# A change to a kernel

A Trainium2 kernel in Tile for eight cores. Each change is traced through the code before it is run; then its result is given, and at the end why.

## The inputs

From the reference program:

~~~python
kernel_name = 'mk_conv_preact_d1_conv_nchw512_bfe97b'
~~~

The reference program's inputs, by name, type and shape, before any split over the cores:

~~~text
x: bfloat16 [32, 512, 64, 64]
L0_conv_conv1_w: bfloat16 [128, 512]
L0_conv_bn1_g: bfloat16 [128]
L0_conv_bn1_b: bfloat16 [128]
L0_conv_bn1_m: bfloat16 [128]
L0_conv_bn1_v: bfloat16 [128]
L0_conv_q_w: bfloat16 [64, 128]
L0_conv_bnq_g: bfloat16 [64]
L0_conv_bnq_b: bfloat16 [64]
L0_conv_bnq_m: bfloat16 [64]
L0_conv_bnq_v: bfloat16 [64]
L0_conv_k_w: bfloat16 [16, 128]
L0_conv_v_w: bfloat16 [32, 128]
L0_conv_bnv_g: bfloat16 [32]
L0_conv_bnv_b: bfloat16 [32]
L0_conv_bnv_m: bfloat16 [32]
L0_conv_bnv_v: bfloat16 [32]
L0_conv_emb: bfloat16 [16, 15, 15]
L0_conv_bn2_g: bfloat16 [128]
L0_conv_bn2_b: bfloat16 [128]
L0_conv_bn2_m: bfloat16 [128]
L0_conv_bn2_v: bfloat16 [128]
L0_conv_conv3_w: bfloat16 [512, 128]
L0_conv_bn3_g: bfloat16 [512]
L0_conv_bn3_b: bfloat16 [512]
L0_conv_bn3_m: bfloat16 [512]
L0_conv_bn3_v: bfloat16 [512]
~~~

## The kernel

This version passes the check below.

~~~python
import numpy as np
import ml_dtypes
from contextlib import ExitStack
from concourse import mybir, bass
from concourse.libnrt import PhysicalAddress, get_dma_mask_from_physical, logical_to_physical_core_id
BF = mybir.dt.bfloat16
F32 = mybir.dt.float32
I32 = mybir.dt.int32
ET = mybir.EngineType
AF = mybir.ActivationFunctionType
OP = mybir.AluOpType
AX = mybir.AxisListType
NARMS = 128
EPS = 1e-5
NB = 4
NC = 8
BASE = (20, 42, 64, 86)
def input_shard_spec():
    return {"x": (("core_a", "core_b", "hbm"), None, None, None)}
def _consts():
    ident = np.eye(128, dtype=np.float32)
    mask = np.zeros((128, 8), np.float32)
    for p in range(128):
        mask[p, p // 16] = 1
    sel = np.zeros((128, 8, 128), np.float32)
    for yp in range(2):
        for xb in range(8):
            for i in range(22):
                x = 8 * xb - 7 + i
                if 0 <= x < 64:
                    sel[yp * 64 + x, xb, 20 + 22 * yp + i] = 1
                    sel[yp * 64 + x, xb, 64 + 22 * yp + i] = 1
    Z = np.zeros((128, 221), np.float32)
    for p in range(16):
        Z[p, 93 + p] = 1
    bd = np.zeros((128, 128), np.float32)
    for p in range(128):
        bd[p, (p // 16) * 16:(p // 16) * 16 + 16] = 1 / 16
    q = np.arange(128)
    r16 = (q[:, None] % 16 == q[None, :] % 16).astype(np.float32)
    r32 = (q[:, None] % 32 == q[None, :] % 32).astype(np.float32)
    hq = (q[:, None] // 16 == np.arange(4)[None, :]).astype(np.float32)
    h2 = (q[:, None] // 32 == np.arange(4)[None, :]).astype(np.float32)
    ones = np.ones((128, 128), np.float32)
    b = np.concatenate([ident, mask, sel.reshape(128, 1024), Z], axis=1)
    f = np.concatenate([bd, r16, r32, ones, ident[:, :32], hq, h2], axis=1)
    return b, f
def kernel(tc, ins, outs):
    with tc.manual_schedule(engines={ET.PE, ET.Activation, ET.DVE}):
        _body(tc, ins, outs)
def _body(tc, ins, outs):
    nc = tc.nc
    out = outs[0]
    P = "L0_conv_"
    x = ins["x"]
    V, S, T, G = nc.vector, nc.scalar, nc.tensor, nc.gpsimd
    cb_np, cf_np = _consts()
    cb_d = nc.inline_tensor(cb_np.astype(ml_dtypes.bfloat16))
    cf_d = nc.inline_tensor(cf_np)
    NG = NB * NC
    XB = 15
    with ExitStack() as es:
        pool = lambda name, bufs: es.enter_context(tc.sbuf_pool(name=name, bufs=bufs))
        const = pool("const", 1)
        xp = pool("xp", XB)
        h1p = pool("h1p", 10)
        w2p = pool("w2p", 2)
        w1p = pool("w1p", 1)
        sm = pool("sm", 2)
        obp = pool("obp", 3)
        rxp = pool("rxp", 2)
        pp = es.enter_context(tc.psum_pool(name="pp", bufs=4))
        pa = es.enter_context(tc.psum_pool(name="pa", bufs=1))
        def ps():
            return pp.tile([128, 512], F32, name="ps")
        X = {}
        def load_x(k, eng):
            b, c = divmod(k, NC)
            t = xp.tile([128, 4, 512], BF, name="x")
            eng.dma_start(out=t[:], in_=x[b, :, 8 * c:8 * c + 8, :].rearrange("(m p) h w -> p m (h w)", p=128))
            X[b, c] = t
        cb = const.tile([128, cb_np.shape[1]], BF, name="cb")
        cf = const.tile([128, cf_np.shape[1]], F32, name="cf")
        w1raw = const.tile([128, 512], BF, name="w1raw")
        w3raw = const.tile([128, 4, 128], BF, name="w3raw")
        qraw = const.tile([64, 128], BF, name="qraw")
        kraw = const.tile([16, 128], BF, name="kraw")
        vraw = const.tile([32, 128], BF, name="vraw")
        eraw = const.tile([16, 225], BF, name="eraw")
        par = const.tile([128, 4, 8], BF, name="par")
        V.memset(par[:], 1.0)
        load_x(0, nc.sync)
        S.dma_start(out=cb[:], in_=cb_d[:, :])
        load_x(1, nc.sync)
        S.dma_start(out=w1raw[:], in_=ins[P + "conv1_w"][:, :])
        S.dma_start(out=eraw[:], in_=ins[P + "emb"].rearrange("k a b -> k (a b)"))
        load_x(2, nc.sync)
        load_x(3, nc.sync)
        S.dma_start(out=cf[:], in_=cf_d[:, :])
        for k in range(4, NC):
            load_x(k, nc.sync)
        def col(ap, n):
            return ap.rearrange("(m p) -> p m", p=n)
        for i, k in enumerate("gbmv"):
            G.dma_start(out=par[:, i, 0:1], in_=col(ins[P + "bn1_" + k], 128))
        for i, k in enumerate("gbmv"):
            G.dma_start(out=par[0:32, i, 7:8], in_=col(ins[P + "bnv_" + k], 32))
        G.dma_start(out=kraw[:], in_=ins[P + "k_w"][:, :])
        G.dma_start(out=vraw[:], in_=ins[P + "v_w"][:, :])
        G.dma_start(out=qraw[:], in_=ins[P + "q_w"][:, :])
        for i, k in enumerate("gbmv"):
            G.dma_start(out=par[0:64, i, 6:7], in_=col(ins[P + "bnq_" + k], 64))
        for i, k in enumerate("gbmv"):
            G.dma_start(out=par[:, i, 5:6], in_=col(ins[P + "bn2_" + k], 128))
        for i, k in enumerate("gbmv"):
            G.dma_start(out=par[:, i, 1:5], in_=col(ins[P + "bn3_" + k], 128))
        nc.sync.dma_start(out=w3raw[:], in_=ins[P + "conv3_w"].rearrange("(m p) c -> p m c", p=128))
        identb = cb[:, 0:128]
        mask = cb[:, 128:136]
        sel = cb[:, 136:1160].rearrange("p (a m) -> p a m", a=8)
        Z = cb[:, 1160:1381]
        bdiag, r16, r32, ones = (cf[:, i * 128:(i + 1) * 128] for i in range(4))
        id32, hq, h2 = cf[:, 512:544], cf[:, 544:548], cf[:, 548:552]
        def rsqrt(y, v, t):
            V.tensor_scalar(y.bitcast(I32), v.bitcast(I32), 1, None, OP.arith_shift_right)
            V.tensor_scalar(y.bitcast(I32), y.bitcast(I32), -1, 0x5F3759DF, OP.mult, OP.add)
            for _ in range(3):
                V.scalar_tensor_tensor(t, y, -0.5, y, OP.mult, OP.mult)
                V.tensor_tensor(t, t, v, OP.mult)
                V.scalar_tensor_tensor(y, t, 1.5, y, OP.add, OP.mult)
        scale = const.tile([128, 8], F32, name="scale")
        shift = const.tile([128, 8], F32, name="shift")
        ptmp = const.tile([128, 8], F32, name="ptmp")
        pvar = const.tile([128, 8], F32, name="pvar")
        w1T = const.tile([128, 4, 128], BF, name="w1T")
        kvw = const.tile([128, 48], BF, name="kvw")
        qrep = const.tile([128, 4, 8, 16], BF, name="qrep")
        dv = const.tile([32, 32], F32, name="dv")
        rq = const.tile([64, 4], F32, name="rq")
        rb = const.tile([128, 8], F32, name="rb")
        vshift = const.tile([128, 32], F32, name="vshift")
        qshift = const.tile([128, 4], F32, name="qshift")
        bn2 = const.tile([128, 8], F32, name="bn2")
        w3T = const.tile([128, 4, 128], BF, name="w3T")
        embX = const.tile([16, 17, 16], BF, name="embX")
        TT = const.tile([128, 2, 4, 8, 16], BF, name="TT")
        s1, b1 = scale[:, 0:1], shift[:, 0:1]
        def params(c0, c1):
            c = slice(c0, c1)
            V.tensor_scalar(pvar[:, c], par[:, 3, c], EPS, None, OP.add)
            rsqrt(scale[:, c], pvar[:, c], ptmp[:, c])
            V.tensor_tensor(scale[:, c], scale[:, c], par[:, 0, c], OP.mult)
            V.tensor_tensor(ptmp[:, c], scale[:, c], par[:, 2, c], OP.mult)
            V.tensor_tensor(shift[:, c], par[:, 1, c], ptmp[:, c], OP.subtract)
        def setup_w1():
            p = ps()
            for m in range(4):
                T.matmul(p[:, m * 128:(m + 1) * 128], w1raw[:, m * 128:(m + 1) * 128], identb, start=True, stop=True)
            S.copy(w1T[:].rearrange("p a b -> p (a b)"), p[:])
        def setup_v():
            V.tensor_scalar(vraw[:], vraw[:], scale[0:32, 7:8], None, OP.mult)
            V.tensor_scalar(dv[:], id32[0:32], shift[0:32, 7:8], None, OP.mult)
            p = ps()
            T.matmul(p[:, 0:16], kraw[:], identb[0:16, 0:16], start=True, stop=True)
            T.matmul(p[:, 16:48], vraw[:], identb[0:32, 0:32], start=True, stop=True)
            T.matmul(p[:, 64:96], ones[0:32, :], dv[:], start=True, stop=True)
            S.copy(kvw[:], p[:, 0:48])
            S.copy(vshift[:], p[:, 64:96])
        def setup_q():
            V.tensor_scalar(qraw[:], qraw[:], scale[0:64, 6:7], None, OP.mult)
            V.tensor_scalar(rq[:], hq[0:64], shift[0:64, 6:7], None, OP.mult)
            p = ps()
            T.matmul(p[:, 0:64], qraw[:], identb[0:64, 0:64], start=True, stop=True)
            T.matmul(p[:, 64:68], r16[0:64, :], rq[:], start=True, stop=True)
            S.copy(qrep[:], p[:, 0:64].rearrange("p (h k) -> p h k", h=4).unsqueeze(2).to_broadcast([128, 4, 8, 16]))
            S.copy(qshift[:], p[:, 64:68])
        def setup_23():
            V.tensor_scalar(rb[:, 0:4], h2, scale[:, 5:6], None, OP.mult)
            V.tensor_scalar(rb[:, 4:8], h2, shift[:, 5:6], None, OP.mult)
            for m in range(4):
                V.tensor_scalar(w3raw[:, m], w3raw[:, m], scale[:, 1 + m:2 + m], None, OP.mult)
            p = ps()
            T.matmul(p[:, 0:8], r32, rb[:], start=True, stop=True)
            S.copy(bn2[:], p[:, 0:8])
            p = ps()
            for m in range(4):
                T.matmul(p[:, m * 128:(m + 1) * 128], w3raw[:, m], identb, start=True, stop=True)
            S.copy(w3T[:].rearrange("p a b -> p (a b)"), p[:])
        def setup_T():
            p = ps()
            for dy in range(15):
                T.matmul(p[0:15, dy * 16:(dy + 1) * 16], eraw[:, dy * 15:(dy + 1) * 15], identb[0:16, 0:16], start=True, stop=True)
            S.copy(embX[0:15, 1:16, :].rearrange("p a b -> p (a b)"), p[0:15, 0:240])
            for s in range(2):
                p = ps()
                p4 = p[:].rearrange("p (x j k) -> p x j k", x=8, j=4)
                for px in range(8):
                    for d in range(4):
                        st = 93 - BASE[d] - px
                        T.matmul(p4[:, px], Z[0:15, st:st + 128], embX[0:15, d + s:d + s + 13:4, :], start=(d == 0), stop=False)
                    T.matmul(p4[:, px, 0], Z[0:16, 93:221], identb[0:16, 0:16], start=False, stop=True)
                S.copy(TT[:, s].rearrange("p j x k -> p x j k"), p4)
        ST = {}
        def stats(b, c, ms=range(4)):
            if c == 0:
                ST[b] = sm.tile([128, 4, 8, 6], F32, name="st")
            for m in ms:
                V.bn_stats(ST[b][:, m, c], X[b, c][:, m])
        A = {}
        def group(b, acc=None):
            mv = sm.tile([128, 4, 2], F32, name="mv")
            nm = 4 if acc is None else 3
            for m in range(nm):
                V.bn_aggr(mv[:, m], ST[b][:, m].rearrange("p a b -> p (a b)"))
            sq = sm.tile([128, 4], F32, name="sq")
            V.tensor_tensor(sq[:, :nm], mv[:, :nm, 0], mv[:, :nm, 0], OP.mult)
            V.tensor_tensor(mv[:, :nm, 1], mv[:, :nm, 1], sq[:, :nm], OP.add)
            if acc is not None:
                V.tensor_reduce(mv[:, 3], acc[:], AX.X, OP.add)
                V.tensor_scalar(mv[:, 3], mv[:, 3], 1.0 / 4096, None, OP.mult)
            p = ps()
            T.matmul(p[:, 0:8], bdiag, mv[:].rearrange("p a b -> p (a b)"), start=True, stop=True)
            gm = sm.tile([128, 4, 2], F32, name="gm")
            V.tensor_copy(gm[:].rearrange("p a b -> p (a b)"), p[:, 0:8])
            V.tensor_tensor(sq[:], gm[:, :, 0], gm[:, :, 0], OP.mult)
            var = sm.tile([128, 4], F32, name="var")
            V.tensor_tensor(var[:], gm[:, :, 1], sq[:], OP.subtract)
            V.tensor_scalar(var[:], var[:], 0.0, EPS, OP.max, OP.add)
            rs = sm.tile([128, 4], F32, name="rs")
            rsqrt(rs[:], var[:], sq[:])
            w1s = sm.tile([128, 4, 128], BF, name="w1s")
            for m in range(4):
                V.tensor_scalar(w1s[:, m], w1T[:, m], rs[:, m:m + 1], None, OP.mult)
            mhl = sm.tile([128, 4, 2], BF, name="mhl")
            V.tensor_copy(mhl[:, :, 0], gm[:, :, 0])
            V.tensor_tensor(mhl[:, :, 1], gm[:, :, 0], mhl[:, :, 0], OP.subtract)
            p = ps()
            for m in range(4):
                T.matmul(p[:, 0:2], w1s[:, m], mhl[:, m], start=(m == 0), stop=(m == 3))
            bias = sm.tile([128, 1], F32, name="bias")
            V.tensor_reduce(bias[:], p[:, 0:2], AX.X, OP.add)
            V.tensor_tensor(bias[:], bias[:], s1, OP.mult)
            V.tensor_tensor(bias[:], b1, bias[:], OP.subtract)
            r1 = sm.tile([128, 4], F32, name="r1")
            V.tensor_scalar(r1[:], rs[:], 1.0, None, OP.add)
            vT = sm.tile([128, 40, 32], BF, name="vT")
            V.memset(vT[:, 0:4], 0.0)
            V.memset(vT[:, 36:40], 0.0)
            A[b] = dict(w1s=w1s, bias=bias, r1=r1, gm=gm, rs=rs, vT=vT, kT=w1p.tile([128, 32, 16], BF, name="kT"))
        def bias3(b):
            b3 = sm.tile([128, 4], F32, name="b3")
            V.tensor_tensor(b3[:], A[b]["gm"][:, :, 0], A[b]["rs"][:], OP.mult)
            V.tensor_tensor(b3[:], shift[:, 1:5], b3[:], OP.subtract)
            A[b]["b3"] = b3
        H = {}
        def conv1(b, c):
            a = A[b]
            p = ps()
            for m in range(4):
                T.matmul(p[:], a["w1s"][:, m], X[b, c][:, m], start=(m == 0), stop=(m == 3))
            h = h1p.tile([128, 512], BF, name="h1")
            S.activation(h[:], p[:], AF.Relu, bias=a["bias"][:], scale=s1)
            H[b, c] = h
        def kv(b, c2, p=None):
            a = A[b]
            p = ps() if p is None else p
            p3 = p[:, 0:384].rearrange("p (a f) -> p a f", a=8)
            for j in range(8):
                T.matmul(p3[:, j], H[b, 2 * c2 + j // 4][:, (j % 4) * 128:(j % 4 + 1) * 128], kvw[:], start=True, stop=True)
            V.tensor_tensor(a["vT"][:, 4 + 8 * c2:12 + 8 * c2], p3[:, :, 16:48], vshift[:].unsqueeze(1).to_broadcast([128, 8, 32]), OP.add)
            mx = sm.tile([128, 8], F32, name="mx")
            V.tensor_reduce(mx[:], p3[:, :, 0:16], AX.X, OP.max)
            e = sm.tile([128, 8, 16], F32, name="e")
            V.tensor_tensor(e[:], p3[:, :, 0:16], mx[:].unsqueeze(2).to_broadcast([128, 8, 16]), OP.subtract)
            S.activation(e[:], e[:], AF.Exp)
            return e, mx, c2
        def kv2(b, t):
            e, mx, c2 = t
            V.tensor_reduce(mx[:], e[:], AX.X, OP.add)
            V.reciprocal(mx[:], mx[:])
            V.tensor_tensor(A[b]["kT"][:, 8 * c2:8 * c2 + 8], e[:], mx[:].unsqueeze(2).to_broadcast([128, 8, 16]), OP.mult)
        def cl(b, p=None):
            a = A[b]
            p = ps() if p is None else p
            for j in range(32):
                T.matmul(p[0:16, 0:32], a["kT"][:, j], a["vT"][:, j + 4], start=(j == 0), stop=(j == 31))
            c = sm.tile([16, 32], BF, name="cl")
            V.tensor_copy(c[:], p[0:16, 0:32])
            a["cl"] = c
        VW = w1p.tile([128, 8, 39, 32], BF, name="VW")
        WN = (16, 16, 7)
        def vw(b, piece, xbs=range(8), both=False):
            a = A[b]
            w0, n = 16 * piece, WN[piece]
            for xb in xbs:
                p = ps()
                T.matmul(p[0:64, 0:n * 32], sel[:, xb, 0:64], a["vT"][:, w0:w0 + n].rearrange("p a b -> p (a b)"), start=True, stop=True, tile_position=(0, 0))
                T.matmul(p[64:128, 0:n * 32], sel[:, xb, 64:128], a["vT"][:, w0 + 1:w0 + 1 + n].rearrange("p a b -> p (a b)"), start=True, stop=True, tile_position=(0, 64))
                dst = VW[:, xb, w0:w0 + n].rearrange("p a b -> p (a b)")
                if both and xb % 2:
                    V.tensor_copy(dst, p[:, 0:n * 32])
                else:
                    S.copy(dst, p[:, 0:n * 32])
        def vwc(b, piece):
            w0 = 16 * piece
            n = min(WN[piece], 33 - w0)
            V.tensor_copy(VW[0:16, :, w0:w0 + n], A[b]["cl"][:].unsqueeze(1).unsqueeze(1).to_broadcast([16, 8, n, 32]))
        QB, PO, AP, HA = {}, {}, {}, {}
        def q_mm(g):
            h = H.pop(divmod(g, NC))
            hv = h[:].rearrange("p (u s a x) -> p s a u x", u=4, s=2, a=8)
            qbd = w2p.tile([128, 64, 4, 8], BF, name="qbd")
            for hd in range(4):
                p = ps()
                for s in range(2):
                    T.matmul(p[:, s * 256:(s + 1) * 256], qrep[:, hd].rearrange("p a b -> p (a b)"), hv[:, s], start=True, stop=True)
                V.scalar_tensor_tensor(qbd[:, :, hd, :], p[:].rearrange("p (g x) -> p g x", x=8), qshift[:, hd:hd + 1],
                                       mask.unsqueeze(1).to_broadcast([128, 64, 8]), OP.add, OP.mult)
            QB[g] = qbd
        def pos_part(g, s, xh, p, js):
            for j in js:
                i0 = 4 * (g % NC) + 2 * j + s
                T.matmul(p[:], TT[:, s, j].rearrange("p a b -> p (a b)"),
                         VW[:, xh * 4:xh * 4 + 4, i0:i0 + 4, :].rearrange("p a b c -> p a (b c)"), start=(j == 1), stop=(j == 0))
        def pos_mm(g):
            pos = w2p.tile([128, 2, 8, 128], BF, name="pos")
            for s in range(2):
                for xh in range(2):
                    p = ps()
                    pos_part(g, s, xh, p, (1, 2, 3, 0))
                    S.copy(pos[:, s, xh * 4:xh * 4 + 4].rearrange("p a b -> p (a b)"), p[:])
            PO[g] = pos
        def apply_mm(g):
            if g % 2 == 0:
                AP[g // 2] = pa.tile([128, 2, 16, 2, 4, 8], F32, name="ap")
            ap = AP[g // 2]
            pos, qbd = PO.pop(g), QB.pop(g)
            for q in range(16):
                for t in range(2):
                    T.matmul(ap[64 * t:64 * t + 64, g % 2, q].rearrange("p a b c -> p (a b c)"), pos[:, q // 8, q % 8, 64 * t:64 * t + 64],
                             qbd[:, q * 4 + 2 * t:q * 4 + 2 * t + 2].rearrange("p a b c -> p (a b c)"), start=True, stop=True, tile_position=(0, 64 * t))
        def ha_evac(k):
            ap = AP.pop(k)
            ha = w2p.tile([128, 2, 512], BF, name="ha")
            hav = ha[:].rearrange("p c (u g x) -> p c u g x", u=4, x=8)
            for hd in range(4):
                for u in range(4):
                    r = slice(32 * u, 32 * u + 32)
                    S.activation(hav[32 * hd:32 * hd + 32, :, u], ap[r, :, :, u % 2, hd, :], AF.Relu,
                                 bias=bn2[r, 4 + hd:5 + hd], scale=bn2[r, hd:hd + 1])
            HA[k] = ha
        def ha_one(g):
            ap = AP[g // 2]
            h = g % 2
            if h == 0:
                HA[g // 2] = w2p.tile([128, 2, 512], BF, name="ha")
            ha = HA[g // 2]
            hav = ha[:, h].rearrange("p (u g x) -> p u g x", u=4, x=8)
            for u in range(4):
                r = slice(32 * u, 32 * u + 32)
                for hd in (0, 1):
                    S.activation(hav[32 * hd:32 * hd + 32, u], ap[r, h, :, u % 2, hd, :], AF.Relu,
                                 bias=bn2[r, 4 + hd:5 + hd], scale=bn2[r, hd:hd + 1])
                for hd in (2, 3):
                    V.tensor_scalar(hav[32 * hd:32 * hd + 32, u], ap[r, h, :, u % 2, hd, :],
                                    bn2[r, hd:hd + 1], bn2[r, 4 + hd:5 + hd], OP.mult, OP.add)
            V.tensor_scalar(ha[64:128, h], ha[64:128, h], 0.0, None, OP.max)
        OB = {}
        def c3_mm(g):
            b, c = divmod(g, NC)
            a = A[b]
            xt = X[b, c]
            ob = obp.tile([128, 4, 512], BF, name="ob")
            tts = []
            for m in range(4):
                V.tensor_scalar(ob[:, m], xt[:, m], a["r1"][:, m:m + 1], a["b3"][:, m:m + 1], OP.mult, OP.add)
            for h in range(2):
                tt = w2p.tile([128, 2, 512], BF, name="tt")
                for m in range(2):
                    p = ps()
                    T.matmul(p[:], w3T[:, 2 * h + m], HA[g // 2][:, g % 2], start=True, stop=True)
                    S.copy(tt[:, m], p[:])
                tts.append(tt)
            OB[g] = (ob, tts)
        def c3_fin(g):
            ob, tts = OB[g]
            xt = X[divmod(g, NC)]
            for h in range(2):
                sl = slice(2 * h, 2 * h + 2)
                V.tensor_tensor(ob[:, sl], tts[h][:], ob[:, sl], OP.add)
                V.tensor_tensor(ob[:, sl], ob[:, sl], xt[:, sl], OP.max)
        def send(g):
            b, c = divmod(g, NC)
            ob, _ = OB.pop(g)
            rx = rxp.tile([128, 7, 4, 512], BF, name="rx")
            def dst(r):
                return out[4 * r + b, :, 8 * c:8 * c + 8, :].rearrange("(m p) h w -> p m (h w)", p=128)
            with tc.collective(replica_groups=[list(range(8))], shared_outs=[rx[:]], sems=2) as cc:
                passed = cc.remote_sem_update_broadcast(cc.sems[1]).ins
                for arm in tc.SwitchCoreId([ET.Pool, ET.SP], n=NARMS):
                    rank = arm.logical % 8
                    base = arm.logical - rank
                    if rank == 0:
                        nc.sync.dma_start(out=dst(0), in_=ob[:])
                        cc.wait_inc(cc.sems[0], 56, acquire=[rx[:]])
                        for r in range(1, 8):
                            nc.sync.dma_start(out=dst(r), in_=rx[:, r - 1])
                    else:
                        t = logical_to_physical_core_id(base, arm.node_id_4 & 1, trn_type="TRN2")
                        lanes = get_dma_mask_from_physical(arm.pa.phys, t)
                        to = PhysicalAddress.from_phys(t)
                        mk = sum(1 << i for i in [i for i in range(16) if lanes >> i & 1][:8])
                        cc.remote_dma(rx[:, rank - 1], ob[:], remote_sem=cc.sems[0], pid=to.pnc, routing_id=to.rid, dma_engine_mask=mk)
                cc.wait_inc(cc.sems[1], passed.remote_sem_inc(), acquire=[rx[:]])
        def phase_a(b):
            t = []
            for c in range(NC):
                conv1(b, c)
                if c % 2 == 0 and c:
                    t.append(kv(b, c // 2 - 1))
                if c % 2 == 1 and c > 1:
                    kv2(b, t[c // 2 - 1])
                if c == 7:
                    vw(b, 0, range(0, 4))
            t.append(kv(b, 3))
            vw(b, 0, range(4, 8))
            kv2(b, t[3])
            cl(b)
            vwc(b, 0)
        acc = const.tile([128, 2, 8], F32, name="acc")
        V.memset(embX[:], 0.0)
        S.copy(ptmp[:], par[:, 0, :])
        for c in range(NC):
            stats(0, c, range(3))
            if c == 5:
                params(0, 8)
                setup_v()
                setup_q()
            junk = w2p.tile([128, 2, 512], BF, name="tt")
            S.activation(junk[:, 0], X[0, c][:, 3], AF.Copy, accum_out=acc[:, 0, c:c + 1])
            S.activation(junk[:, 1], X[0, c][:, 3], AF.Square, accum_out=acc[:, 1, c:c + 1])
            if c == 0:
                setup_w1()
            if c == 1:
                setup_T()
        group(0, acc)
        scr = pa.tile([128, 4, 512], F32, name="ap")
        conv1(0, 0)
        conv1(0, 1)
        conv1(0, 2)
        t0 = kv(0, 0)
        conv1(0, 3)
        conv1(0, 4)
        t1 = kv(0, 1)
        kv2(0, t0)
        conv1(0, 5)
        vw(0, 0, range(0, 3), both=True)
        kv2(0, t1)
        conv1(0, 6)
        t2 = kv(0, 2, scr[:, 0])
        vw(0, 0, range(3, 6), both=True)
        conv1(0, 7)
        kv2(0, t2)
        vw(0, 0, range(6, 8), both=True)
        t3 = kv(0, 3, scr[:, 1])
        setup_23()
        kv2(0, t3)
        q_mm(0)
        pos0 = w2p.tile([128, 2, 8, 128], BF, name="pos")
        pb = [ps() for _ in range(4)]
        for i in range(4):
            pos_part(0, i // 2, i % 2, pb[i], (1, 2, 3))
        cl(0, scr[:, 2])
        vwc(0, 0)
        for i in range(4):
            pos_part(0, i // 2, i % 2, pb[i], (0,))
            if i % 2:
                V.tensor_copy(pos0[:, i // 2, 4:8].rearrange("p a b -> p (a b)"), pb[i][:])
            else:
                S.copy(pos0[:, i // 2, 0:4].rearrange("p a b -> p (a b)"), pb[i][:])
        PO[0] = pos0
        bias3(0)
        apply_mm(0)
        ha_one(0)
        c3_mm(0)
        c3_fin(0)
        for k in range(NC, XB):
            load_x(k, nc.sync)
        send(0)
        q_mm(1)
        pos_mm(1)
        apply_mm(1)
        ha_one(1)
        c3_mm(1)
        c3_fin(1)
        load_x(XB, S)
        send(1)
        AP.pop(0)
        vw(0, 1)
        vwc(0, 1)
        q_mm(2)
        pos_mm(2)
        apply_mm(2)
        q_mm(3)
        pos_mm(3)
        apply_mm(3)
        ha_evac(1)
        q_mm(4)
        pos_mm(4)
        for c in range(4):
            stats(1, c)
        for g in range(2, NG):
            b, c = divmod(g, NC)
            n = b + 1
            k = g - 1 + XB
            if k < NB * NC:
                load_x(k, S)
            c3_mm(g)
            if g + 3 < NG:
                q_mm(g + 3)
                pos_mm(g + 3)
            c3_fin(g)
            if g + 2 < NG:
                apply_mm(g + 2)
                if g % 2:
                    ha_evac((g + 1) // 2)
            send(g)
            if g == 2 or (c == 1):
                vw(b, 2)
                vwc(b, 2)
            if n < NB:
                if c < 4 and g > 1:
                    stats(n, 2 * c)
                    stats(n, 2 * c + 1)
                if c == 3:
                    group(n)
                    bias3(n)
                if c == 4:
                    phase_a(n)
                if c == 6:
                    vw(n, 1)
                    vwc(n, 1)
~~~

## The check

Each version is built for the chip and then run in the instruction-level simulator with its race detector on. The run must end, and the outputs must be finite and agree with the reference within bounds. A version can fail by a data race, a semaphore race, a deadlock, NaN or inf, wrong values, a read of memory that it has not written, or a refusal by the build. The simulator fills memory that was never written with NaN and refuses most reads of bytes that still belong to an earlier tile. Tile gives a tile its slot at its first write; tiles of one tag take their slots in the order in which the code first writes them, while other ready work may be reordered; a deadlock over slots is found when the kernel is built.

## Change 1, to the kernel above

~~~diff
--- before.py
+++ after.py
@@ -87,8 +87,11 @@
         kraw = const.tile([16, 128], BF, name="kraw")
         vraw = const.tile([32, 128], BF, name="vraw")
         eraw = const.tile([16, 225], BF, name="eraw")
-        par = const.tile([128, 4, 8], BF, name="par")
-        V.memset(par[:], 1.0)
+        parA = const.tile([128, 4, 3], BF, name="parA")
+        parB = const.tile([128, 4, 5], BF, name="parB")
+        V.memset(parA[:], 1.0)
+        warm = const.tile([128, 2], F32, name="warm")
+        V.memset(warm[:], 1.0)
         load_x(0, nc.sync)
         S.dma_start(out=cb[:], in_=cb_d[:, :])
         load_x(1, nc.sync)
@@ -102,18 +105,18 @@
         def col(ap, n):
             return ap.rearrange("(m p) -> p m", p=n)
         for i, k in enumerate("gbmv"):
-            G.dma_start(out=par[:, i, 0:1], in_=col(ins[P + "bn1_" + k], 128))
+            G.dma_start(out=parA[:, i, 0:1], in_=col(ins[P + "bn1_" + k], 128))
         for i, k in enumerate("gbmv"):
-            G.dma_start(out=par[0:32, i, 7:8], in_=col(ins[P + "bnv_" + k], 32))
+            G.dma_start(out=parA[0:32, i, 1:2], in_=col(ins[P + "bnv_" + k], 32))
         G.dma_start(out=kraw[:], in_=ins[P + "k_w"][:, :])
         G.dma_start(out=vraw[:], in_=ins[P + "v_w"][:, :])
         G.dma_start(out=qraw[:], in_=ins[P + "q_w"][:, :])
         for i, k in enumerate("gbmv"):
-            G.dma_start(out=par[0:64, i, 6:7], in_=col(ins[P + "bnq_" + k], 64))
+            G.dma_start(out=parA[0:64, i, 2:3], in_=col(ins[P + "bnq_" + k], 64))
         for i, k in enumerate("gbmv"):
-            G.dma_start(out=par[:, i, 5:6], in_=col(ins[P + "bn2_" + k], 128))
+            G.dma_start(out=parB[:, i, 4:5], in_=col(ins[P + "bn2_" + k], 128))
         for i, k in enumerate("gbmv"):
-            G.dma_start(out=par[:, i, 1:5], in_=col(ins[P + "bn3_" + k], 128))
+            G.dma_start(out=parB[:, i, 0:4], in_=col(ins[P + "bn3_" + k], 128))
         nc.sync.dma_start(out=w3raw[:], in_=ins[P + "conv3_w"].rearrange("(m p) c -> p m c", p=128))
         identb = cb[:, 0:128]
         mask = cb[:, 128:136]
@@ -128,10 +131,13 @@
                 V.scalar_tensor_tensor(t, y, -0.5, y, OP.mult, OP.mult)
                 V.tensor_tensor(t, t, v, OP.mult)
                 V.scalar_tensor_tensor(y, t, 1.5, y, OP.add, OP.mult)
-        scale = const.tile([128, 8], F32, name="scale")
-        shift = const.tile([128, 8], F32, name="shift")
-        ptmp = const.tile([128, 8], F32, name="ptmp")
-        pvar = const.tile([128, 8], F32, name="pvar")
+        scA = const.tile([128, 3], F32, name="scA")
+        shA = const.tile([128, 3], F32, name="shA")
+        scB = const.tile([128, 5], F32, name="scB")
+        shB = const.tile([128, 5], F32, name="shB")
+        ptA = const.tile([128, 3], F32, name="ptA")
+        ptB = const.tile([128, 5], F32, name="ptB")
+        pvB = const.tile([128, 5], F32, name="pvB")
         w1T = const.tile([128, 4, 128], BF, name="w1T")
         kvw = const.tile([128, 48], BF, name="kvw")
         qrep = const.tile([128, 4, 8, 16], BF, name="qrep")
@@ -144,22 +150,23 @@
         w3T = const.tile([128, 4, 128], BF, name="w3T")
         embX = const.tile([16, 17, 16], BF, name="embX")
         TT = const.tile([128, 2, 4, 8, 16], BF, name="TT")
-        s1, b1 = scale[:, 0:1], shift[:, 0:1]
-        def params(c0, c1):
-            c = slice(c0, c1)
-            V.tensor_scalar(pvar[:, c], par[:, 3, c], EPS, None, OP.add)
-            rsqrt(scale[:, c], pvar[:, c], ptmp[:, c])
-            V.tensor_tensor(scale[:, c], scale[:, c], par[:, 0, c], OP.mult)
-            V.tensor_tensor(ptmp[:, c], scale[:, c], par[:, 2, c], OP.mult)
-            V.tensor_tensor(shift[:, c], par[:, 1, c], ptmp[:, c], OP.subtract)
+        s1, b1 = scA[:, 0:1], shA[:, 0:1]
+        def affine(par, sc, sh, t, r):
+            V.tensor_tensor(sc, r, par[:, 0], OP.mult)
+            V.tensor_tensor(t, sc, par[:, 2], OP.mult)
+            V.tensor_tensor(sh, par[:, 1], t, OP.subtract)
+        def params_b():
+            V.tensor_scalar(pvB[:], parB[:, 3], EPS, None, OP.add)
+            rsqrt(scB[:], pvB[:], ptB[:])
+            affine(parB, scB[:], shB[:], ptB[:], scB[:])
         def setup_w1():
             p = ps()
             for m in range(4):
                 T.matmul(p[:, m * 128:(m + 1) * 128], w1raw[:, m * 128:(m + 1) * 128], identb, start=True, stop=True)
             S.copy(w1T[:].rearrange("p a b -> p (a b)"), p[:])
         def setup_v():
-            V.tensor_scalar(vraw[:], vraw[:], scale[0:32, 7:8], None, OP.mult)
-            V.tensor_scalar(dv[:], id32[0:32], shift[0:32, 7:8], None, OP.mult)
+            V.tensor_scalar(vraw[:], vraw[:], scA[0:32, 1:2], None, OP.mult)
+            V.tensor_scalar(dv[:], id32[0:32], shA[0:32, 1:2], None, OP.mult)
             p = ps()
             T.matmul(p[:, 0:16], kraw[:], identb[0:16, 0:16], start=True, stop=True)
             T.matmul(p[:, 16:48], vraw[:], identb[0:32, 0:32], start=True, stop=True)
@@ -167,18 +174,18 @@
             S.copy(kvw[:], p[:, 0:48])
             S.copy(vshift[:], p[:, 64:96])
         def setup_q():
-            V.tensor_scalar(qraw[:], qraw[:], scale[0:64, 6:7], None, OP.mult)
-            V.tensor_scalar(rq[:], hq[0:64], shift[0:64, 6:7], None, OP.mult)
+            V.tensor_scalar(qraw[:], qraw[:], scA[0:64, 2:3], None, OP.mult)
+            V.tensor_scalar(rq[:], hq[0:64], shA[0:64, 2:3], None, OP.mult)
             p = ps()
             T.matmul(p[:, 0:64], qraw[:], identb[0:64, 0:64], start=True, stop=True)
             T.matmul(p[:, 64:68], r16[0:64, :], rq[:], start=True, stop=True)
             S.copy(qrep[:], p[:, 0:64].rearrange("p (h k) -> p h k", h=4).unsqueeze(2).to_broadcast([128, 4, 8, 16]))
             S.copy(qshift[:], p[:, 64:68])
         def setup_23():
-            V.tensor_scalar(rb[:, 0:4], h2, scale[:, 5:6], None, OP.mult)
-            V.tensor_scalar(rb[:, 4:8], h2, shift[:, 5:6], None, OP.mult)
-            for m in range(4):
-                V.tensor_scalar(w3raw[:, m], w3raw[:, m], scale[:, 1 + m:2 + m], None, OP.mult)
+            V.tensor_scalar(rb[:, 0:4], h2, scB[:, 4:5], None, OP.mult)
+            V.tensor_scalar(rb[:, 4:8], h2, shB[:, 4:5], None, OP.mult)
+            for m in range(4):
+                V.tensor_scalar(w3raw[:, m], w3raw[:, m], scB[:, m:m + 1], None, OP.mult)
             p = ps()
             T.matmul(p[:, 0:8], r32, rb[:], start=True, stop=True)
             S.copy(bn2[:], p[:, 0:8])
@@ -207,30 +214,44 @@
             for m in ms:
                 V.bn_stats(ST[b][:, m, c], X[b, c][:, m])
         A = {}
-        def group(b, acc=None):
+        RS0 = []
+        GR = {}
+        def group_mm(b, acc=None):
             mv = sm.tile([128, 4, 2], F32, name="mv")
             nm = 4 if acc is None else 3
             for m in range(nm):
                 V.bn_aggr(mv[:, m], ST[b][:, m].rearrange("p a b -> p (a b)"))
-            sq = sm.tile([128, 4], F32, name="sq")
-            V.tensor_tensor(sq[:, :nm], mv[:, :nm, 0], mv[:, :nm, 0], OP.mult)
-            V.tensor_tensor(mv[:, :nm, 1], mv[:, :nm, 1], sq[:, :nm], OP.add)
+            sq = sm.tile([128, 8], F32, name="sq")
             if acc is not None:
                 V.tensor_reduce(mv[:, 3], acc[:], AX.X, OP.add)
+                V.tensor_tensor(sq[:, :nm], mv[:, :nm, 0], mv[:, :nm, 0], OP.mult)
                 V.tensor_scalar(mv[:, 3], mv[:, 3], 1.0 / 4096, None, OP.mult)
+            else:
+                V.tensor_tensor(sq[:, :nm], mv[:, :nm, 0], mv[:, :nm, 0], OP.mult)
+            V.tensor_tensor(mv[:, :nm, 1], mv[:, :nm, 1], sq[:, :nm], OP.add)
             p = ps()
             T.matmul(p[:, 0:8], bdiag, mv[:].rearrange("p a b -> p (a b)"), start=True, stop=True)
+            GR[b] = p, sq
+        def group(b):
+            p, sq = GR.pop(b)
             gm = sm.tile([128, 4, 2], F32, name="gm")
             V.tensor_copy(gm[:].rearrange("p a b -> p (a b)"), p[:, 0:8])
-            V.tensor_tensor(sq[:], gm[:, :, 0], gm[:, :, 0], OP.mult)
-            var = sm.tile([128, 4], F32, name="var")
-            V.tensor_tensor(var[:], gm[:, :, 1], sq[:], OP.subtract)
-            V.tensor_scalar(var[:], var[:], 0.0, EPS, OP.max, OP.add)
-            rs = sm.tile([128, 4], F32, name="rs")
-            rsqrt(rs[:], var[:], sq[:])
+            V.tensor_tensor(sq[:, 0:4], gm[:, :, 0], gm[:, :, 0], OP.mult)
+            nv = 7 if b == 0 else 4
+            var = sm.tile([128, 7], F32, name="var")
+            if b == 0:
+                V.tensor_scalar(var[:, 4:7], parA[:, 3], EPS, None, OP.add)
+            V.tensor_tensor(var[:, 0:4], gm[:, :, 1], sq[:, 0:4], OP.subtract)
+            V.tensor_scalar(var[:, 0:4], var[:, 0:4], 0.0, EPS, OP.max, OP.add)
+            rs = sm.tile([128, 7], F32, name="rs")
+            rsqrt(rs[:, 0:nv], var[:, 0:nv], sq[:, 0:nv])
+            if b == 0:
+                RS0.append(rs)
             w1s = sm.tile([128, 4, 128], BF, name="w1s")
             for m in range(4):
                 V.tensor_scalar(w1s[:, m], w1T[:, m], rs[:, m:m + 1], None, OP.mult)
+            if b == 0:
+                affine(parA, scA[:], shA[:], ptA[:], rs[:, 4:7])
             mhl = sm.tile([128, 4, 2], BF, name="mhl")
             V.tensor_copy(mhl[:, :, 0], gm[:, :, 0])
             V.tensor_tensor(mhl[:, :, 1], gm[:, :, 0], mhl[:, :, 0], OP.subtract)
@@ -242,15 +263,15 @@
             V.tensor_tensor(bias[:], bias[:], s1, OP.mult)
             V.tensor_tensor(bias[:], b1, bias[:], OP.subtract)
             r1 = sm.tile([128, 4], F32, name="r1")
-            V.tensor_scalar(r1[:], rs[:], 1.0, None, OP.add)
+            V.tensor_scalar(r1[:], rs[:, 0:4], 1.0, None, OP.add)
             vT = sm.tile([128, 40, 32], BF, name="vT")
             V.memset(vT[:, 0:4], 0.0)
             V.memset(vT[:, 36:40], 0.0)
             A[b] = dict(w1s=w1s, bias=bias, r1=r1, gm=gm, rs=rs, vT=vT, kT=w1p.tile([128, 32, 16], BF, name="kT"))
         def bias3(b):
             b3 = sm.tile([128, 4], F32, name="b3")
-            V.tensor_tensor(b3[:], A[b]["gm"][:, :, 0], A[b]["rs"][:], OP.mult)
-            V.tensor_tensor(b3[:], shift[:, 1:5], b3[:], OP.subtract)
+            V.tensor_tensor(b3[:], A[b]["gm"][:, :, 0], A[b]["rs"][:, 0:4], OP.mult)
+            V.tensor_tensor(b3[:], shB[:, 0:4], b3[:], OP.subtract)
             A[b]["b3"] = b3
         H = {}
         def conv1(b, c):
@@ -349,6 +370,10 @@
                     S.activation(hav[32 * hd:32 * hd + 32, :, u], ap[r, :, :, u % 2, hd, :], AF.Relu,
                                  bias=bn2[r, 4 + hd:5 + hd], scale=bn2[r, hd:hd + 1])
             HA[k] = ha
+        def nodep(avoid, key, i):
+            i = getattr(i, "ins", i)
+            tc.declare_no_dep(i, group=avoid, reason="disjoint partition blocks")
+            tc.add_to_no_dep_group(key, i)
         def ha_one(g):
             ap = AP[g // 2]
             h = g % 2
@@ -356,14 +381,17 @@
                 HA[g // 2] = w2p.tile([128, 2, 512], BF, name="ha")
             ha = HA[g // 2]
             hav = ha[:, h].rearrange("p (u g x) -> p u g x", u=4, x=8)
+            key = "ha%d" % g
             for u in range(4):
                 r = slice(32 * u, 32 * u + 32)
-                for hd in (0, 1):
-                    S.activation(hav[32 * hd:32 * hd + 32, u], ap[r, h, :, u % 2, hd, :], AF.Relu,
-                                 bias=bn2[r, 4 + hd:5 + hd], scale=bn2[r, hd:hd + 1])
-                for hd in (2, 3):
-                    V.tensor_scalar(hav[32 * hd:32 * hd + 32, u], ap[r, h, :, u % 2, hd, :],
-                                    bn2[r, hd:hd + 1], bn2[r, 4 + hd:5 + hd], OP.mult, OP.add)
+                for hd in (0, 2, 1, 3):
+                    if hd < 2:
+                        i = S.activation(hav[32 * hd:32 * hd + 32, u], ap[r, h, :, u % 2, hd, :], AF.Relu,
+                                         bias=bn2[r, 4 + hd:5 + hd], scale=bn2[r, hd:hd + 1])
+                    else:
+                        i = V.tensor_scalar(hav[32 * hd:32 * hd + 32, u], ap[r, h, :, u % 2, hd, :],
+                                            bn2[r, hd:hd + 1], bn2[r, 4 + hd:5 + hd], OP.mult, OP.add)
+                    nodep(key + "v" if hd < 2 else key + "s", key + "s" if hd < 2 else key + "v", i)
             V.tensor_scalar(ha[64:128, h], ha[64:128, h], 0.0, None, OP.max)
         OB = {}
         def c3_mm(g):
@@ -429,21 +457,19 @@
             vwc(b, 0)
         acc = const.tile([128, 2, 8], F32, name="acc")
         V.memset(embX[:], 0.0)
-        S.copy(ptmp[:], par[:, 0, :])
+        S.activation(warm[:, 1:2], warm[:, 0:1], AF.Exp)
         for c in range(NC):
             stats(0, c, range(3))
-            if c == 5:
-                params(0, 8)
-                setup_v()
-                setup_q()
             junk = w2p.tile([128, 2, 512], BF, name="tt")
             S.activation(junk[:, 0], X[0, c][:, 3], AF.Copy, accum_out=acc[:, 0, c:c + 1])
             S.activation(junk[:, 1], X[0, c][:, 3], AF.Square, accum_out=acc[:, 1, c:c + 1])
             if c == 0:
                 setup_w1()
-            if c == 1:
+            if c == 2:
                 setup_T()
-        group(0, acc)
+        group_mm(0, acc)
+        group(0)
+        setup_v()
         scr = pa.tile([128, 4, 512], F32, name="ap")
         conv1(0, 0)
         conv1(0, 1)
@@ -454,6 +480,7 @@
         t1 = kv(0, 1)
         kv2(0, t0)
         conv1(0, 5)
+        setup_q()
         vw(0, 0, range(0, 3), both=True)
         kv2(0, t1)
         conv1(0, 6)
@@ -463,8 +490,9 @@
         kv2(0, t2)
         vw(0, 0, range(6, 8), both=True)
         t3 = kv(0, 3, scr[:, 1])
+        params_b()
+        kv2(0, t3)
         setup_23()
-        kv2(0, t3)
         q_mm(0)
         pos0 = w2p.tile([128, 2, 8, 128], BF, name="pos")
         pb = [ps() for _ in range(4)]
@@ -515,26 +543,35 @@
             k = g - 1 + XB
             if k < NB * NC:
                 load_x(k, S)
-            c3_mm(g)
+            if g % 2:
+                c3_mm(g)
+                c3_fin(g)
+            if n < NB and c == 3:
+                stats(n, 6)
+                stats(n, 7)
             if g + 3 < NG:
                 q_mm(g + 3)
                 pos_mm(g + 3)
-            c3_fin(g)
+            if g % 2 == 0:
+                c3_mm(g)
+                c3_fin(g)
+            if n < NB and c == 3:
+                group_mm(n)
             if g + 2 < NG:
                 apply_mm(g + 2)
                 if g % 2:
                     ha_evac((g + 1) // 2)
+            if n < NB and c == 3:
+                group(n)
+                bias3(n)
             send(g)
             if g == 2 or (c == 1):
                 vw(b, 2)
                 vwc(b, 2)
             if n < NB:
-                if c < 4 and g > 1:
+                if c < 3 and g > 1:
                     stats(n, 2 * c)
                     stats(n, 2 * c + 1)
-                if c == 3:
-                    group(n)
-                    bias3(n)
                 if c == 4:
                     phase_a(n)
                 if c == 6:
~~~

### Trace

1. The hunks, in order.
- `par` splits into `parA` [128,4,3] and `parB` [128,4,5], and only `parA` is memset. A `warm` tile is added.
- The DMA destinations are renumbered to match.
- `scale`, `shift`, `ptmp` and `pvar` become A/B tiles. `params` becomes `affine` and `params_b`.
- `setup_v`, `setup_q` and `setup_23` are re-indexed.
- `group` splits into `group_mm` and `group`, with `GR[b]` holding a PSUM tile. `sq` is 8 wide; `var` and `rs` are 7 wide.
- `bias3` reads `rs[:, 0:4]` and `shB[:, 0:4]`.
- `ha_one` gains `nodep` on its ScalarE and VectorE instructions, with head order 0, 2, 1, 3.
- `setup_v`, `setup_q`, `setup_T`, `params_b` and `setup_23` move.
- In the loop, `c3_mm`, `c3_fin`, `stats`, `group_mm` and `group` move.

2. Does unmemset `parB` leave unwritten bytes? For each i in 0..3, `parB[:, i, 4:5]` takes bn2 on 128 partitions and `parB[:, i, 0:4]` takes bn3 as [128,4]. All 4 x 5 columns are covered, so no fill is needed. In `parA`, bnv fills 32 partitions and bnq 64; the rest hold the memset 1.0, so the rsqrt there stays finite. `warm` is fully memset before Exp reads column 0.

3. Who writes the A scales before their readers? In `group(0)`, `var[:, 4:7]` comes from `parA[:, 3]`. `var[:, 0:4]` follows, and `rsqrt(rs[:, 0:7], ...)` covers both with `sq[:, 0:7]` as scratch, whose earlier value was already consumed by the subtract. `affine(parA, scA[:], shA[:], ptA[:], rs[:, 4:7])` then fills `scA` and `shA`. The first reader is `bias * s1`, later in the same function, and `setup_v()` comes after that. For b > 0, nv = 4, so columns 4:7 of `var` and `rs` are neither written nor read; `r1` and `bias3` slice 0:4. This closes.

4. Who writes the B scales before use? `params_b()` precedes `setup_23()` and `bias3(0)`. In it, `affine` multiplies `scB` in place on identical bytes, then forms `ptB` and `shB`. `setup_23` reads `scB[:, 4:5]` for bn2 and `scB[:, m:m + 1]` for bn3, which matches the DMA columns.

5. Do the moved setup blocks come late? `kvw` and `vshift` are written by `setup_v()` before `kv(0, 0)`. `qrep` and `qshift` are written after `conv1(0, 5)`, before `q_mm(0)`. `TT` is written at c == 2 of the stats loop, before `pos_part`. `w3T` and `bn2` are written before `ha_one(0)` and `c3_mm(0)`. Each producer precedes its reader.

6. Does holding `p` from `group_mm(n)` to `group(n)` block a slot? At g = 3, `group_mm(1)` takes one of four `ps` slots. Then `apply_mm(5)` and `ha_evac(2)` use tag `ap` only. `group(1)` copies `p` out before asking for its next `ps`. The same sequence holds at g = 11 and 19, so no wait loops back.

7. Do the statistics keep all eight chunks? For n = 1, chunks 0..3 come before the loop, 4 and 5 at g = 2, and 6 and 7 at g = 3. For n = 2, chunks 0..5 come at g = 8, 9, 10 and 6, 7 at g = 11, before `group_mm(2)`. X tile 23 is needed at g = 11, and loads by then reach k = 11 - 1 + 15 = 25.

8. Do the `c3` moves upset buffers? At g = 2, `q_mm(5)` and `pos_mm(5)` run before `c3_mm(2)`. HA[1] was evacuated before the loop, and QB then holds 4 and 5, which fits two slots. At g = 4, HA[2] was evacuated at g = 3. `c3_fin` follows `c3_mm` directly, so its two `tt` tiles are consumed before the next pair. At g = 30 both prefetch branches are off. `vT`, `r1` and `rs` of batch n replace those of batch n - 2, whose last reads lie in earlier iterations.

9. What does `nodep` remove? A ScalarE instruction gets `avoid` = "ha0v" and joins "ha0s"; a VectorE one gets the reverse. Within one `ha_one` call, dependencies between the two engines are therefore declared away in both directions. On the output, ScalarE writes `hav[0:32]` and `hav[32:64]`, VectorE writes `hav[64:96]` and `hav[96:128]`. Those bytes are disjoint, and the closing max on `ha[64:128, h]` follows the writes of its own engine. `c3_mm` is in neither group, so its dependencies stay.

10. The same instructions also read `ap`; do the partition blocks there differ? For u = 0, ScalarE reads `ap[0:32, h, :, 0, 0, :]` and VectorE reads `ap[0:32, h, :, 0, 2, :]`. The partitions are the same `r`. One h holds 16 x 2 x 4 x 8 = 1024 fp32, which is 4 KiB or two banks. Each instruction walks q = 0..15 across both: q 0..7 in the first, 8..15 in the second. So both engines read the same two banks in the same 32-partition quadrant, at different columns.

11. Is anything else keeping those two reads apart? Both become ready once `apply_mm(0)` has finished on TensorE. No statement in the loop makes `V.tensor_scalar` depend on `S.activation` or the reverse; each engine's queue orders only its own stream. The order 0, 2, 1, 3 pairs the engines within each u, so overlap at u = 0 is the natural schedule. `ha_one(1)` repeats this at h = 1.

12. Do two reads matter? The Trainium skill, in its PSUM page, states that ScalarE and VectorE reading one bank and quadrant at once raise a collision, disjoint columns and read against read included, and that readers may get wrong data. The declared reason, "disjoint partition blocks", fits `ha` but not `ap`. The earlier form left this pair to Tile's bank-level dependencies, which the new declaration waives. Whether the builder keeps a bank wait in spite of it is not shown.

13. Weighing: parameters, slots, moved blocks and statistics close. One fault stands: unordered ScalarE and VectorE reads of the same banks and quadrant of `ap`, first met in `ha_one(0)`. The values themselves would be right if the reads did not collide. The forecast is a PSUM bank conflict, with some doubt over how far the waiver reaches and whether a read pair is reported.

Verdict before the run: it fails with a data race (chance of passing: 39 in 100).

### Result

The version failed with a data race.

~~~text
concourse.bass_interp.WorkerRaceCondition: Worker process crashed during simulation: 1 (exit code 1), 2 (exit code 1), 3 (exit code 1), 4 (exit code 1), 5 (exit code 1), 6 (exit code 1), 7 (exit code 1), 8 (exit code 1)
Worker 1 raised bass_rust.PsumBankConflict: PSUM bank conflict (core 0): DVE READ(ap_704) and the earlier Activation READ(ap_704) both use PSUM bank 4, partitions 0-31, and nothing orders them: the earlier instruction is Activation instruction #50 and engine DVE is only synchronized with Activation instructions through #49. Two engines may not access one 2048-byte PSUM bank within the same 32-partition quadrant at the same time, reads included and whether or not their bytes overlap (here partitions 0-31 on Activation and 0-31 on DVE): the bank is one single-ported RAM per partition and the har [cut]
Prior Instruction I-738 : ACT Activation wait:S[PE_88]>=282 out=[dt.bfloat16@ha_737_set:[[1024, 32], [1, 128]]] in=[dt.float32@ap_704_set:[[2048, 32], [64, 16], [1, 8]], dt.float32@bn2_200_set+4:[[8, 32], [1, 1]], dt.float32@bn2_200_set:[[8, 32], [1, 1]], 0] func=ActivationFunctionType.Relu  layer=timed_kernel
Current Instruction I-739 : DVE TensorScalarPtr wait:S[PE_88]>=282 out=[dt.bfloat16@ha_737_set+65536:[[1024, 32], [1, 128]]] in=[dt.float32@ap_704_set+16:[[2048, 32], [64, 16], [1, 8]], dt.float32@bn2_200_set+2:[[8, 32], [1, 1]], dt.float32@bn2_200_set+6:[[8, 32], [1, 1]]] op0=AluOpType.mult reverse0=False op1=AluOpType.add reverse1=False apply_transpose=False is_tensor_scalar_addr=False is_scalar_tensor_tensor=False is_tensor_tensor_scan=False negate_second_output=False  layer=timed_kernel
~~~

## Trying a fix

Step 11 found it: Activation I-738 and DVE I-739 are the u = 0 reads for heads 0 and 2 of `ap_704`, bank 4, partitions 0-31. Both carry only the PE wait, 282, since `nodep` waived the wait on Activation #50; the waiver must go.

~~~diff
--- before.py
+++ after.py
@@ -371,8 +371,4 @@
                                  bias=bn2[r, 4 + hd:5 + hd], scale=bn2[r, hd:hd + 1])
             HA[k] = ha
-        def nodep(avoid, key, i):
-            i = getattr(i, "ins", i)
-            tc.declare_no_dep(i, group=avoid, reason="disjoint partition blocks")
-            tc.add_to_no_dep_group(key, i)
         def ha_one(g):
             ap = AP[g // 2]
@@ -382,15 +378,13 @@
             ha = HA[g // 2]
             hav = ha[:, h].rearrange("p (u g x) -> p u g x", u=4, x=8)
-            key = "ha%d" % g
             for u in range(4):
                 r = slice(32 * u, 32 * u + 32)
                 for hd in (0, 2, 1, 3):
                     if hd < 2:
-                        i = S.activation(hav[32 * hd:32 * hd + 32, u], ap[r, h, :, u % 2, hd, :], AF.Relu,
-                                         bias=bn2[r, 4 + hd:5 + hd], scale=bn2[r, hd:hd + 1])
+                        S.activation(hav[32 * hd:32 * hd + 32, u], ap[r, h, :, u % 2, hd, :], AF.Relu,
+                                     bias=bn2[r, 4 + hd:5 + hd], scale=bn2[r, hd:hd + 1])
                     else:
-                        i = V.tensor_scalar(hav[32 * hd:32 * hd + 32, u], ap[r, h, :, u % 2, hd, :],
-                                            bn2[r, hd:hd + 1], bn2[r, 4 + hd:5 + hd], OP.mult, OP.add)
-                    nodep(key + "v" if hd < 2 else key + "s", key + "s" if hd < 2 else key + "v", i)
+                        V.tensor_scalar(hav[32 * hd:32 * hd + 32, u], ap[r, h, :, u % 2, hd, :],
+                                        bn2[r, hd:hd + 1], bn2[r, 4 + hd:5 + hd], OP.mult, OP.add)
             V.tensor_scalar(ha[64:128, h], ha[64:128, h], 0.0, None, OP.max)
         OB = {}
~~~

Without the declarations Tile again orders every ScalarE and VectorE pair on one bank of `ap`, in `ha_one(0)` and `ha_one(1)` alike; the order 0, 2, 1, 3 stays and forms no cycle, since each wait points to an earlier instruction. No tile or slot is added. The remaining risk is a second fault in the code after the first `ha_one`, such as the moved `c3_mm` and `group` calls, which recount cleanly. Chance of passing: 88 in 100.

The patched version passed the check.

The run confirms that the waiver was the fault; the patched version was not run on a chip. The patch cures it by returning to Tile's bank-level tracking, which also orders reads in different quadrants of one bank, more than the rule needs. It gives up the ScalarE and VectorE overlap in `ha_one` that the declarations were for. The head order 0, 2, 1, 3 stays, and so does the rest of the change. `nodep` had no other caller.

## Why change 1 failed

The rule that decides the case is that at most one engine at a time may use one PSUM bank within one 32-partition quadrant, reads included. It stands in the message and in the Trainium skill's PSUM page. Before the change, the bank-level tracking of Tile serialized these reads.

A chip's results would be harmed if the reads overlap: the skill page reports a ScalarE read against a VectorE read as a measured collision, in which the colliding readers mostly get wrong data.

The trace in hindsight. The forecast before the first run was right. Steps 10 and 12 decided it, and both hold.

Step 6 is false in "use tag `ap` only": `ha_evac(2)` also takes a slot of tag `ha` from `w2p`. That is SBUF, so its finding about `ps` slots stands. Step 1 is inexact for `pvar`: only `pvB` exists, and the A variances go to `var[:, 4:7]`, as step 3 says.

The failing run settles both doubts of steps 12 and 13: no bank wait survived the waiver between this pair, and a read pair is reported. The pass of the patched version bears out step 13's finding that parameters, slots, moved blocks and statistics close, as far as the check tests them.

To carry over. When a change declares that instructions on two different engines need no dependency, check every PSUM operand, read or written: disjoint columns do not separate them, different banks or 32-partition quadrants do.
